# A change to a kernel

A Trainium2 kernel in raw Bass. Each change is traced through the code before it is run; then its result is given, and at the end why.

## The inputs

The reference program's inputs, by name, type and shape:

~~~text
L0_attn_x: float32 [16, 512, 128]
L0_attn_wave_w: float32 [16, 128]
L0_attn_wave_b: float32 [16]
L0_attn_kernel_w: float32 [512, 128]
L0_attn_kernel_b: float32 [512]
L0_attn_out_w: float32 [128, 128]
L0_ffn_w12: float32 [8, 512, 128]
L0_ffn_w3: float32 [8, 128, 256]
L0_ffn_gate_w: float32 [8, 128]
L0_c: float32 [16, 128]
L0_wmod: float32 [128, 768]
~~~

## The kernel

This version passes the check below. Parts that the changes do not touch are left out, as marked.

~~~python
import concourse.bass as bass
from concourse import mybir
from contextlib import ExitStack
B, L, C = 16, 512, 128
HEADS, D, TAPS, BINS = 8, 16, 32, 64
P = 128
RES = 8
HP = 64
PAIRS = B // 2
NJ = L // P
TILES = RES * HEADS
NR = PAIRS * RES
NT = PAIRS * TILES
# ... lines 14 to 16 left out
EDGES = BINS - 1
KALL = HEADS * PADK
ROWS = 32
# ... lines 20 to 23 left out
SCALE = 2.0 ** 27
GATE = 2.0 ** 90
EXPERTS, FF = 8, 256
HALVES = FF // P
TOP = 2
ASSIGNED = TOP * B * L
# ... lines 30 to 35 stand in the diff
EPS = 1e-5
MAX_FREQ, MIN_FREQ = 16.0, 1.0
def unit_order():
    order = [("ht", 0, 0), ("ht", 0, 1)] + [("ptt", 0, n) for n in range(4)] + [("count", 0), ("dl", 0, 0), ("dl", 0, 1)]
    for T in range(NT):
# ... lines 41 to 48 left out
        if h >= 6 and r == 3 and i:
            order.append(("h2", i - 1, h - 6))
        if h >= 6 and i + 1 < PAIRS:
            order += {2: [("ht", i + 1, h - 6)], 4: [("ptt", i + 1, h - 6)], 5: [("ptt", i + 1, h - 4)], 6: [("dl", i + 1, h - 6)]}.get(r, [])
    return order + [("h2", PAIRS - 1, 0), ("h2", PAIRS - 1, 1)]
def side_order():
    order = [("wave", 0), ("bins", 0), ("bins", 1)]
    for T in range(NT):
# ... lines 57 to 85 left out
def build(nc, x, wave_wT, wave_b, kern_wT, kern_b, out_wT, w12T, w3T, gateT, cT, wmod,
# ... lines 87 to 89 left out
    def rows(ap, extra):
        return bass.AP(ap.tensor, ap.offset, [list(ap.ap[0])] + [list(e) for e in extra])
# ... lines 92 to 100 left out
    slots = nc.dram_tensor("slot_scratch", [EXPERTS * CAP + SPARE * P, ROW], fp32, kind="Internal")
    yscr = nc.dram_tensor("y_scratch", [ASSIGNED + (EXPERTS + SPARE) * P, C], fp32, kind="Internal")
    ctx = ExitStack()
    with ctx:
        def sb(name, shape, dt=fp32):
            return ctx.enter_context(nc.sbuf_tensor(name, shape, dt))
# ... lines 107 to 113 left out
        tokpos = sb("tokpos", [P, RES + 1])
        ident = sb("ident", [P, P])
        identb = sb("identb", [P, P], bf16)
        iota = sb("iota", [P, EXPERTS])
# ... lines 118 to 128 left out
        mb = sb("mb", [P, 6, C])
        mb1 = sb("mb1", [P, 2, C])
        stats = sb("stats", [P, 2, RES, 6])
        mv = sb("mv", [P, 2, RES, 2])
        var = sb("var", [P, 2, RES])
        rstd = sb("rstd", [P, 2, RES])
# ... lines 135 to 163 left out
        hrow = sb("hrow", [P, TOP, RES, ROW])
        xo = sb("xo", [P, RES, C])
# ... lines 166 to 177 left out
        idrow = sb("idrow", [P, TOP, RES])
        trash = sb("trash", [P, EXPERTS + SPARE])
        tiles = sb("tiles", [P, SLOT_TILES + 1])
        rk = sb("rk", [P, RES + 1, EXPERTS])
        first = sb("first", [P, EXPERTS])
# ... lines 183 to 185 left out
        spots = sb("spots", [P, TOP, RES])
        spotu = sb("spotu", [P, TOP * RES], u32)
        padu = sb("padu", [P, EXPERTS], u32)
        fill = sb("fill", [P, EXPERTS])
        filli = sb("filli", [P, EXPERTS], i32)
        fillt = sb("fillt", [P, EXPERTS], i32)
        ntile = sb("ntile", [P, EXPERTS])
        upto = sb("upto", [P, 2, EXPERTS])
        hop = sb("hop", [P, EXPERTS])
# ... lines 195 to 200 stand in the diff
        flat = kn[:, :, :, :].rearrange("p s h k -> p (s h k)")
        wm = flat[:, 0:6 * C]
        stage = att[:, :, :].rearrange("p a n -> p (a n)")
        stages = [stage[:, 0:1024], stage[:, 1024:1536], stage[:, 1536:1536 + QUAD * EDGES]]
        zeros = flat[:, QUAD * 512:QUAD * 512 + KALL]
        w12 = flat[:, 0:EXPERTS * 2 * FF]
        w3 = hgr[:, PAIRS % 2, :]
        xt = dl[:, :, :, :, :].rearrange("p s j h k -> p (s j h k)")[:, 0:XRING * ROW].rearrange("p (s n) -> p s n", s=XRING)
        zrow = att[:, :, :].rearrange("p a n -> p (a n)")[:, 0:EXPERTS * ROW].rearrange("p (e n) -> p e n", n=ROW)
        xT = ee[:, 0, 0:2 * P].rearrange("p (s n) -> p s n", s=2)
        sh = ee[:, 1, :].rearrange("p (s n) -> p s n", s=2)
        hid = aw[:, 0, 0:512].rearrange("p (s n) -> p s n", s=2)
        hidT = aw[:, 1, 0:512].rearrange("p (s n) -> p s n", s=2)
        yrow = aw[:, 2, 0:YRING * P].rearrange("p (s n) -> p s n", s=YRING)
        idu = sb("idu", [P, XRING], u32)
        y1 = att[:, 0:4, :].rearrange("p a n -> p (a n)").rearrange("p (s n) -> p s n", s=2)
        y2 = att[:, 4:8, :].rearrange("p a n -> p (a n)").rearrange("p (s n) -> p s n", s=2)
        xm = [xc[:, 0, :], xc[:, 1, :], xc[:, 2, :]] + [ht[:, n, :, :].rearrange("p r t -> p (r t)") for n in range(2)]
        xm += [t[:, :, :].rearrange("p r c -> p (r c)") for t in (hx, h2t, xo)]
        gbm = yt[:, 0:RES // 2, :].rearrange("p r n -> p (r n)").rearrange("p (f c) -> p f c", c=C)
# ... lines 221 to 227 stand in the diff
        s_stage = [sem(f"stage_loaded{n}") for n in range(3)]
        s_in, s_late, s_kw = sem("modulation_inputs_loaded"), sem("late_consts_loaded"), sem("k_weights_scaled")
        s_fm, s_mp = sem("first_modulation_ready"), sem("first_modulation_on_rows")
        s_xl, s_rs1, s_rs2, s_h = sem("x_loaded"), sem("first_deviation"), sem("second_deviation"), sem("h_ready")
        s_c1, s_c2 = sem("first_centred"), sem("second_centred")
        s_in1, s_in2 = sem("first_inverse_ready"), sem("second_inverse_ready")
# ... lines 234 to 245 left out
        s_ga, s_ow, s_xo, s_gc, s_sc = sem("gains_loaded"), sem("out_weights_scaled"), sem("x_new"), sem("h2_ready"), sem("scores_read")
        s_oh, s_gd, s_tg, s_gate = (sem("choice_masks"), sem("score_gap"), sem("gap_tanh"),
                                           sem("gates_in_rows"))
        s_sd = sem("side_product")
        s_kept, s_m1, s_ch, s_pch = sem("pair_kept"), sem("first_modulation_loaded"), sem("dve_step"), sem("pool_step")
        s_rk, s_hk, s_slot, s_scat = sem("ranks_read"), sem("rows_ready"), sem("spots_ready"), sem("rows_scattered")
        s_w, s_spare, s_pad2, s_tab = sem("expert_weights_loaded"), sem("spare_filled"), sem("pad_spots_ready"), sem("tile_table_ready")
        s_pads = [sem(f"pads_scattered{e}") for e in range(EXPERTS)]
        s_zrow = sem("zero_rows_ready")
        s_xt = [sem(f"slots_loaded{n}") for n in range(XRING)]
        s_xp, s_xe, s_hp, s_si, s_hid = sem("slots_turned"), sem("slots_evicted"), sem("hidden_product"), sem("silu_ready"), sem("hidden_ready")
        s_up, s_ue, s_zp, s_ze, s_idu = sem("hidden_turned"), sem("hidden_evicted"), sem("expert_product"), sem("expert_rows"), sem("targets_ready")
# ... lines 258 to 274 left out
        def _(sp):
# ... lines 276 to 296 left out
            for n in range(SPARE):
                sp.dma_start(slots[EXPERTS * CAP + n * P:EXPERTS * CAP + n * P + P, :], hrow[:, 0, n, :]).then_inc(s_spare, 16)
# ... lines 299 to 315 left out
            def modulation_in(i):
# ... lines 317 to 319 left out
                for b in range(2):
                    sp.dma_start(mb[HP * b:HP * b + HP, :, :].rearrange("p a c -> p (a c)"), row[b]).then_inc(s_modld, 16)
            def gains_in(i):
                if i:
                    sp.wait_ge(s_ow, i)
                for b in range(2):
                    sp.dma_start(gab[:, b, :], bass.AP(modscr, (2 * i + b) * 6 * C + 2 * C, [[0, P], [1, C]])).then_inc(s_ga, 16)
# ... lines 327 to 356 left out
            def kept_out(i):
                sp.wait_ge(s_xo, 2 * i + 2)
                sp.dma_start(xscr[i, :, :], xo[:, :, :].rearrange("p r c -> p (r c)")).then_inc(s_kept, 16)
# ... lines 360 to 369 left out
            for i in range(PAIRS):
                for r in range(RES):
# ... lines 372 to 376 left out
                    if r == 1 and i:
                        kept_out(i - 1)
# ... lines 379 to 391 left out
                        bins_in(R + 2)
            sp.wait_ge(s_kf, NR)
            sp.wait_ge(s_kd, NR)
# ... lines 395 to 407 stand in the diff
                at = spots_of[j % 4]
                if j >= XRING:
                    sp.wait_ge(s_ze, j - XRING + 1)
                    sp.wait_ge(s_idu, j - XRING + 1)
                sp.dma_start(xt[:, s, :], slots[bass.ds(at, P), :]).then_inc(s_xt[s], 16)
# ... lines 413 to 418 left out
            def fetch(f, s):
                for k, dst in enumerate((y1, y2)):
                    o = (k * PAIRS + f) * RES * P
                    sp.dma_start(dst[:, s, :], yscr[o:o + RES * P, :].rearrange("(p r) c -> p (r c)", r=RES)).then_inc(s_xf[s], 16)
            def store(f):
                sp.wait_ge(s_o, f + 1)
# ... lines 425 to 432 stand in the diff
            for n in range(YRING):
                sp.wait_ge(s_ys[n], 16 * len(range(n, SLOT_TILES, YRING)))
            fetch(0, 0)
# ... lines 436 to 443 left out
        def _(pool):
# ... lines 445 to 453 left out
            def step(ins):
                steps_done[0] += 1
                ins.then_inc(s_pch, 1)
                pool.wait_ge(s_pch, steps_done[0])
            def polished(which, i):
                pool.wait_ge(s_rs1 if which == 0 else s_rs2, i + 1)
# ... lines 460 to 466 left out
                pool.tensor_scalar(shift[:, which, :], t, -1.0, None, ALU.mult).then_inc(s_in1 if which == 0 else s_in2, 1)
# ... lines 468 to 472 left out
            def first_norm(i, half):
                pool.wait_ge(s_c1, RES * (i - 1) + RES // 2 * (half + 1))
# ... lines 475 to 478 left out
            def second_norm(i, half):
                pool.wait_ge(s_c2, RES * i + RES // 2 * (half + 1))
                last = modulated(hrow[:, 0, :, 0:C], mb[:, 4, :], mb[:, 3, :], half)
                if half:
                    last.then_inc(s_gc, 1)
            def out_weights(i):
# ... lines 485 to 487 left out
                pool.tensor_tensor(owg[:, :, :].rearrange("p (b g) c -> p b g c", b=2), ow[:, :, :].rearrange("p (b g) c -> p b g c", b=2),
                                   rows(gab[:, 0, :], [[C, 2], [0, HALF], [1, C]]), ALU.mult).then_inc(s_ow, 1)
            def rows_kept(i):
                pool.wait_ge(s_gc, i + 1)
                pool.tensor_copy(hrow[:, 1, :, 0:C], hrow[:, 0, :, 0:C])
                pool.tensor_scalar(hrow[:, :, :, C], idrow[:, :, :], float(i * RES * P), None, ALU.add).then_inc(s_hk, 1)
            def gates(i):
                pool.wait_ge(s_tg, i + 1)
                pool.tensor_scalar(hrow[:, 0, :, C + 1], tg[:, :], 0.5, 0.5, ALU.mult, ALU.add)
                pool.tensor_scalar(hrow[:, 1, :, C + 1], tg[:, :], -0.5, 0.5, ALU.mult, ALU.add).then_inc(s_gate, 1)
            def scattered(i, r, pace):
                pool.wait_ge(s_aw, pace)
                if r == 0:
                    pool.wait_ge(s_slot, i + 1)
                    pool.wait_ge(s_hk, i + 1)
                    pool.wait_ge(s_gate, i + 1)
                for k in range(TOP):
                    pool.indirect_dma_start(out=slots[:, :], out_offset=bass.IndirectOffsetOnAxis(ap=spotu[:, k * RES + r:k * RES + r + 1], axis=0),
                                            in_=hrow[:, k, r, :], in_offset=None).then_inc(s_scat, 16)
# ... lines 507 to 538 left out
            def edge_terms(R):
# ... lines 540 to 544 left out
                pool.tensor_tensor(kr[:, R % 2, :], kr[:, R % 2, :], kd[:, R % 2, :], ALU.mult).then_inc(s_kr, 1)
            def ends(R):
                k = kn[:, R % KRING, :, :]
                pool.wait_ge(s_eld[R % 2], 16 * (R // 2 + 1))
                pool.tensor_scalar(ka[:, R % 2, :, 0], k[:, :, LO], TAPS * SCALE, None, ALU.mult).then_inc(s_kf, 1)
# ... lines 550 to 554 left out
            pool.tensor_copy(identb[:, :], ident[:, :]).then_inc(s_set, 1)
# ... lines 556 to 561 left out
            pool.tensor_copy(hrow[:, 0, 0:SPARE, C], trash[:, EXPERTS:EXPERTS + SPARE]).then_inc(s_zrow, 1)
# ... lines 563 to 569 left out
            for i in range(PAIRS):
                last, more = i - 1, i + 1 < PAIRS
                for r in range(RES):
# ... lines 573 to 595 left out
                    if r == 0:
                        if more:
                            polished(0, i + 1)
                        if i >= 2:
                            scattered(i - 2, 6, R * HEADS + 6)
                    if r == 1 and i:
                        polished(1, last)
                    if r == 1 and more:
# ... lines 604 to 607 left out
                    if r == 3:
                        if more:
                            params(i + 1)
                        if i:
                            rows_kept(last)
                    if r == 5 and i:
                        scattered(last, 0, R * HEADS + 5)
                    if r == 6 and i:
                        scattered(last, 2, R * HEADS + 5)
                    if r == 7 and i:
# ... lines 618 to 638 stand in the diff
                pool.indirect_dma_start(out=yscr[:, :], out_offset=bass.IndirectOffsetOnAxis(ap=idu[:, s:s + 1], axis=0),
                                        in_=yrow[:, y, :], in_offset=None).then_inc(s_ys[y], 16)
        @block.scalar
        def _(act):
# ... lines 643 to 645 left out
            for n in range(2):
                act.activation(mod[:, n * 384:n * 384 + 384], ps[n][0:B, 0:384], ACT.Copy).then_inc(s_silu, 1)
            act.wait_ge(s_stage[0], 16)
            act.activation(cn[:, :, :].rearrange("p q n -> p (q n)"), stages[0], ACT.Copy).then_inc(s_cast, 1)
            def h_turned(i, n):
                act.wait_ge(s_at, UNIT["ht", i, n] + 1)
                act.activation(ht[:, i % 2, 4 * n:4 * n + 4, :].rearrange("p r t -> p (r t)"), ps_t[UNIT["ht", i, n] % 2][:, :], ACT.Copy).then_inc(s_ev, 1)
            def centred(which, i, r):
                if r == 0:
                    act.wait_ge(s_in2 if which else s_in1, i + 1)
                    if which and i:
                        act.wait_ge(s_scat, 16 * TOP * RES * i)
                    elif which:
# ... lines 659 to 662 left out
                src = xo[:, r, :] if which else xc[:, i % 3, r * C:r * C + C].rearrange("p (h d) -> p h d", d=D)
                dst = hrow[:, 0, r, 0:C] if which else by_head(hx[:, r, :])
                act.activation(dst, src, ACT.Identity, bias=shift[:, which, r:r + 1], scale=rstd[:, which, r:r + 1]).then_inc(s_c2 if which else s_c1, 1)
            def waves(i):
                act.wait_ge(s_wv, i + 1)
                act.activation(freq[:, :, :], rows(wv[:, 0, 0:1], [[2, TILES]]), ACT.Tanh, scale=0.5)
                act.activation(rows(x3[:, 0, 2:3], [[3, TILES]]), rows(wv[:, 0, 1:2], [[2, TILES]]), ACT.Tanh).then_inc(s_tanh, 1)
            def params_turned(i, n):
                act.wait_ge(s_at, UNIT["ptt", i, n] + 1)
                act.activation(ptt[:, i % 2, 4 * n:4 * n + 4, :].rearrange("p r t -> p (r t)"), ps_t[UNIT["ptt", i, n] % 2][:, :], ACT.Copy).then_inc(s_ev, 1)
            def steps_turned(i, b):
                act.wait_ge(s_at, UNIT["dl", i, b] + 1)
                act.activation(dl[:, i % 2, :, :, D * b:D * b + D], ps_t[UNIT["dl", i, b] % 2][:, :].rearrange("p (j d h) -> p j h d", h=HEADS, d=D),
                               ACT.Copy).then_inc(s_ev, 1)
            def h2_turned(i, n):
                act.wait_ge(s_at, UNIT["h2", i, n] + 1)
                act.activation(h2t[:, 4 * n:4 * n + 4, :].rearrange("p r t -> p (r t)"), ps_t[UNIT["h2", i, n] % 2][:, :], ACT.Copy).then_inc(s_ev, 1)
            def gap_tanh(i):
                act.wait_ge(s_gd, i + 1)
                if i:
                    act.wait_ge(s_gate, i)
                act.activation(tg[:, :], gd[:, :], ACT.Tanh, scale=0.5).then_inc(s_tg, 1)
            def counted(R):
                act.wait_ge(s_at, UNIT["count", R] + 1)
                if R >= 2:
                    act.wait_ge(s_kr, R - 1)
                act.activation(en[:, R % 2, :], ps_t[UNIT["count", R] % 2][:, 0:HEADS * EDGES], ACT.Identity, scale=SCALE).then_inc(s_ev, 1)
            def gap(T):
# ... lines 691 to 694 left out
                act.activation(ps_s[T % BANKS][:, :], ps_s[T % BANKS][:, :], ACT.Relu, scale=f27[:, i % 2, r, h:h + 1]).then_inc(s_e, 1)
            def tile_evicted(T):
# ... lines 697 to 700 left out
                act.activation(att[:, h, :], ps_t[UNIT["tile", T] % 2][:, :], ACT.Copy).then_inc(s_ev, 1)
            def edge_evicted(R, g):
# ... lines 703 to 705 left out
                act.activation(att[:, HEADS + g, :], ps_t[UNIT["edge", R, g] % 2][:, :], ACT.Copy).then_inc(s_ev, 1)
            def copied(R):
# ... lines 708 to 711 left out
                act.activation(yt[:, r, :], ps_y[:, 0:HALF * P], ACT.Copy).then_inc(s_yy, 1)
# ... lines 713 to 722 left out
            for T in range(NT):
                i, R, r, h = T // TILES, T // HEADS, T // HEADS % RES, T % HEADS
                last, more = i - 1, i + 1 < PAIRS
# ... lines 726 to 729 left out
                if h == 1 and R + 1 < NR:
                    counted(R + 1)
# ... lines 732 to 737 left out
                if i:
                    if 1 <= h + RES * (r - 2) <= RES:
                        centred(1, last, h + RES * (r - 2) - 1)
                    if r == 3 and h >= 6:
                        h2_turned(last, h - 6)
                    if (r, h) == (4, 5):
                        gap_tanh(last)
                if more:
# ... lines 746 to 751 left out
                    if r == 4 and h >= 6:
                        params_turned(i + 1, h - 6)
                    if r == 5 and h >= 6:
                        params_turned(i + 1, h - 4)
# ... lines 756 to 764 stand in the diff
                    act.wait_ge(s_hid, j - 1)
                act.activation(sh[:, j % 2, :], ps_h[j % 2][:, 0:FF], ACT.Silu).then_inc(s_si, 1)
            def hidden_out(j):
# ... lines 768 to 780 stand in the diff
                    silu(j + 1)
# ... lines 782 to 787 stand in the diff
            pe.wait_ge(s_silu, 1)
            for n in range(2):
                nc.tensor.matmul(ps[n][0:B, 0:384], cs[:, :], wm[:, n * 384:n * 384 + 384], start=True, stop=True).then_inc(s_modps, 1)
            pe.wait_ge(s_fm, 1)
            for b in range(2):
                last = nc.tensor.matmul(side[HP * b:HP * b + HP, 0:2 * C], rows(ident[0:B, b:b + 1], [[0, HP]]), mod[:, 0:2 * C], start=True, stop=True)
# ... lines 794 to 805 left out
            def aside(*tag):
# ... lines 807 to 809 left out
                if u:
# ... lines 811 to 813 left out
                    elif old[0] == "rank":
                        pe.wait_ge(s_rk, old[1] + 1)
                    elif old[0] == "out":
                        pe.wait_ge(s_xo, 2 * old[1] + old[2] + 1)
                    elif old[0] == "gate":
                        pe.wait_ge(s_sc, old[1] + 1)
# ... lines 820 to 829 left out
            def h2_turned(i, n):
                if n == 0:
                    pe.wait_ge(s_gc, i + 1)
                bank = unit("h2", i, n)
                for r in range(4):
                    last = nc.tensor.transpose(bank[:, r * P:r * P + P], hrow[:, 0, 4 * n + r, 0:C], ident[:, :])
                last.then_inc(s_at, 1)
# ... lines 837 to 933 left out
            def scores(i):
                pe.wait_ge(s_ev, EVICTION["h2", i, 1])
                if i == 0:
                    pe.wait_ge(s_late, NLATE)
                bank = aside("gate", i)
                for r in range(RES):
                    last = nc.tensor.matmul(bank[:, r * 8:r * 8 + 8], h2t[:, r, :], gw[:, :], start=True, stop=True)
                last.then_inc(s_sd, 1)
            def ranks(i):
                pe.wait_ge(s_oh, i + 1)
                bank = aside("rank", i)
                nc.tensor.matmul(bank[:, 0:(RES + 1) * EXPERTS], tri[:, 0, :], both[:, :, :].rearrange("p r e -> p (r e)"), start=True, stop=False)
                for r in range(RES):
                    n = RES - r
                    last = nc.tensor.matmul(bank[:, (r + 1) * EXPERTS:(RES + 1) * EXPERTS], tri[:, 1, :],
                                            rows(both[:, r, 0:1], [[0, n], [1, EXPERTS]]), start=False, stop=(r == RES - 1))
                last.then_inc(s_sd, 1)
# ... lines 951 to 966 left out
            for T in range(NT):
                i, R, r, h = T // TILES, T // HEADS, T // HEADS % RES, T % HEADS
                last, more = i - 1, i + 1 < PAIRS
# ... lines 970 to 992 left out
                if i:
                    if (r, h) == (0, 7):
                        outputs(last, 1)
                    if r == 3 and h >= 6:
                        h2_turned(last, h - 6)
                    if (r, h) == (4, 1):
                        scores(last)
                    if (r, h) == (5, 1):
                        ranks(last)
                if more:
# ... lines 1003 to 1010 left out
                    if r == 6 and h >= 6:
                        steps_turned(i + 1, h - 6)
                if (r, h) == (6, 1):
# ... lines 1014 to 1028 stand in the diff
                    pe.wait_ge(s_hid, j - 1)
# ... lines 1030 to 1053 stand in the diff
                                                                                min_val=0, max_val=EXPERTS - 1)[1]
                if j + 2 < SLOT_TILES:
                    slots_turned(j + 2)
                if 0 <= j + 1 < SLOT_TILES:
                    hidden(j + 1)
                if 0 <= j < SLOT_TILES:
                    hidden_turned(j)
                if 0 <= j - 1 < SLOT_TILES:
                    second(j - 1)
        @block.vector
        def _(dve):
            n = [0]
            base = [0]
            def link(ins):
                n[0] += 1
                ins.then_inc(s_ch, 1)
                dve.wait_ge(s_ch, base[0] + n[0])
            def fence():
                nc.vector.memset(cell[:, :], 0.0)
            def spread(which, src, n):
                for r in range(4 * n, 4 * n + 4):
                    ins = nc.vector.bn_stats(stats[:, which, r, :], src[:, r * C:r * C + C])
                link(ins)
            def deviation(which, done):
                fence()
                for r in range(RES):
                    ins = nc.vector.bn_aggr(mv[:, which, r, :], stats[:, which, r, :])
                link(ins)
                nc.vector.tensor_tensor(var[:, which, :], rows(mv[:, which, 0, 1:2], [[2, RES]]), tiny[:, :], ALU.add).then_inc(done, 1)
# ... lines 1083 to 1096 left out
            nc.vector.tensor_scalar(mod[:, C:2 * C], mod[:, C:2 * C], 1.0, None, ALU.add).then_inc(s_fm, 1)
            dve.wait_ge(s_in1, 1)
            for r in range(RES):
                ins = nc.vector.tensor_scalar(by_head(hx[:, r, :]), xc[:, 0, r * C:r * C + C].rearrange("p (h d) -> p h d", d=D), mv[:, 0, r, 0:1], rstd[:, 0, r:r + 1], ALU.subtract, ALU.mult)
# ... lines 1101 to 1103 left out
            nc.vector.tensor_tensor(hx[:, :, :], hx[:, :, :], rows(side[:, 0:1], [[0, RES], [1, C]]), ALU.add).then_inc(s_h, 1)
            dve.wait_ge(s_silu, 3)
            link(nc.vector.tensor_scalar(mod[:, 4 * C:5 * C], mod[:, 4 * C:5 * C], 1.0, None, ALU.add))
            for a in (2, 5):
# ... lines 1108 to 1112 left out
                nc.vector.tensor_tensor(g, msign[:, :], mabs[:, :], ALU.mult).then_inc(s_mod, 1)
# ... lines 1114 to 1116 left out
            nc.vector.tensor_scalar(kbias[:, :], kbias[:, :], 1 / SCALE, None, ALU.mult).then_inc(s_kw, 1)
            dve.wait_ge(s_late, NLATE)
            link(nc.vector.tensor_scalar(first[:, :], iota[:, :], float(CAP), None, ALU.mult))
            def ranks_read(i):
                dve.wait_ge(s_sd, SIDE["rank", i] + 1)
                link(nc.vector.tensor_copy(rk[:, :, :].rearrange("p r e -> p (r e)"), side[:, 0:(RES + 1) * EXPERTS]))
                nc.vector.memset(cell[:, :], 0.0).then_inc(s_rk, 1)
            def spotted(i, part):
                if part == 0:
                    link(nc.vector.tensor_tensor(spot[:, :, :], rk[:, 0:RES, :], rows(first[:, :], [[0, RES], [1, EXPERTS]]), ALU.add))
                    nc.vector.tensor_tensor(first[:, :], first[:, :], rk[:, RES, :], ALU.add)
                    nc.vector.tensor_tensor(spot1[:, :, :], oh1[:, :, :], spot[:, :, :], ALU.mult)
                    link(nc.vector.tensor_tensor(spot2[:, :, :], oh2[:, :, :], spot[:, :, :], ALU.mult))
                else:
                    nc.vector.reduce_sum(spots[:, 0, :], spot1[:, :, :], AX.X)
                    link(nc.vector.reduce_sum(spots[:, 1, :], spot2[:, :, :], AX.X))
                    if i:
                        dve.wait_ge(s_scat, 16 * TOP * RES * i)
                    nc.vector.tensor_copy(spotu[:, :], spots[:, :, :].rearrange("p k r -> p (k r)")).then_inc(s_slot, 1)
            def waves(i):
                dve.wait_ge(s_sd, SIDE["wave", i] + 1)
                nc.vector.tensor_tensor(wv[:, :, :], side[:, 0:RES * 16].rearrange("p (r w) -> p r w", w=16),
                                        rows(wbias[:, :], [[0, RES], [1, 2 * HEADS]]), ALU.add).then_inc(s_wv, 1)
            def periods(i):
                dve.wait_ge(s_tanh, i + 1)
                half = (MAX_FREQ - MIN_FREQ) / 2
                f = freq[:, :, :].rearrange("p r h -> p (r h)")
                link(nc.vector.scalar_tensor_tensor(f, f, half, middle[:, :], ALU.mult, ALU.add))
                nc.vector.reciprocal(rows(x3[:, 0, 0:1], [[3, TILES]]), f).then_inc(s_fa, 1)
            def binned(R):
# ... lines 1147 to 1151 left out
                nc.vector.tensor_tensor(kn[:, R % KRING, :, LO:LO + BINS], side[:, :].rearrange("p (h k) -> p h k", k=BINS),
                                        kbias[:, :].rearrange("p (h k) -> p h k", k=BINS), ALU.add).then_inc(s_kn, 1)
            def weighted(T):
# ... lines 1155 to 1163 left out
                for a, b, o in ((0, r, 0), (r, RES, 1)):
                    if a < b:
                        ins = nc.vector.scalar_tensor_tensor(dst[:, a:b, :], src[:, a:b, :], -TAPS * SCALE,
                                                             rows(ks[:, R % 2, h, o:o + 1], [[0, b - a], [1, HP]]), ALU.max, ALU.mult)
                ins.then_inc(s_aw, 1)
# ... lines 1169 to 1174 left out
            def new_x(i, n):
                dve.wait_ge(s_sd, SIDE["out", i, n] + 1)
                if i:
                    dve.wait_ge(s_kept, 16 * i)
                nc.vector.tensor_tensor(xo[:, 4 * n:4 * n + 4, :].rearrange("p r c -> p (r c)"), side[:, :],
                                        xc[:, i % 3, 4 * n * C:4 * n * C + 4 * C], ALU.add).then_inc(s_xo, 1)
            def scores(i):
                dve.wait_ge(s_sd, SIDE["gate", i] + 1)
                link(nc.vector.tensor_copy(sc[:, :, :], side[:, 0:RES * 8].rearrange("p (r e) -> p r e", e=8)))
                nc.vector.memset(cell[:, :], 0.0).then_inc(s_sc, 1)
                for r in range(RES):
                    ins = nc.vector.max(top[:, r, :], sc[:, r, :])
                link(ins)
            def choices(i):
                fence()
                for r in range(RES):
                    ins = nc.vector.max_index(topi[:, r, :], top[:, r, :], sc[:, r, :])
                link(ins)
                if i:
                    dve.wait_ge(s_tg, i)
                nc.vector.tensor_tensor(gd[:, :], rows(top[:, 0, 0:1], [[8, RES]]), rows(top[:, 0, 1:2], [[8, RES]]), ALU.subtract).then_inc(s_gd, 1)
            def masks(i):
                link(nc.vector.tensor_copy(topf[:, :, :], topi[:, :, :]))
                it = rows(iota[:, :], [[0, RES], [1, EXPERTS]])
# ... lines 1199 to 1204 stand in the diff
            binned(1)
            for T in range(2):
                weighted(T)
            for T in range(NT):
                i, R, r, h = T // TILES, T // HEADS, T // HEADS % RES, T % HEADS
                last, more = i - 1, i + 1 < PAIRS
                if T + 2 < NT:
# ... lines 1212 to 1216 left out
                if more:
# ... lines 1218 to 1227 left out
                if i:
# ... lines 1229 to 1234 left out
                    if (r, h) == (4, 2):
                        scores(last)
                    if (r, h) == (4, 4):
                        choices(last)
                    if (r, h) == (4, 5):
                        masks(last)
                    if (r, h) == (5, 2):
                        ranks_read(last)
                    if (r, h) == (5, 3):
# ... lines 1244 to 1249 stand in the diff
                    second_spread(i, 0)
            i = PAIRS - 1
# ... lines 1252 to 1300 stand in the diff
                    dve.wait_ge(s_up, j - 1)
                nc.vector.tensor_tensor(hid[:, j % 2, :], sh[:, j % 2, :], ps_h[j % 2][:, FF:2 * FF], ALU.mult).then_inc(s_hid, 1)
            def targets(j):
                s = j % XRING
                dve.wait_ge(s_xt[s], 16 * (j // XRING + 1))
                if j >= XRING:
                    dve.wait_ge(s_ys[j % YRING], 16 * ((j - XRING) // YRING + 1))
                nc.vector.tensor_copy(idu[:, s:s + 1], xt[:, s, C:C + 1]).then_inc(s_idu, 1)
# ... lines 1309 to 1311 left out
            for j in range(SLOT_TILES):
                if j + 2 < SLOT_TILES:
                    slots_out(j + 2)
# ... lines 1315 to 1320 stand in the diff
                dve.wait_ge(s_xf[s], 32 * (f // 2 + 1))
                if f >= 2:
                    dve.wait_ge(s_out[s], 16 * (f // 2))
                link(nc.vector.tensor_tensor(xf[:, s, :], y1[:, s, :], y2[:, s, :], ALU.add))
                link(nc.vector.tensor_tensor(xf[:, s, :].rearrange("p (r c) -> p r c", c=C), xf[:, s, :].rearrange("p (r c) -> p r c", c=C),
                                             rows(gbm[:, f, :], [[0, RES], [1, C]]), ALU.mult))
                nc.vector.tensor_tensor(xf[:, s, :], xf[:, s, :], xm[f], ALU.add).then_inc(s_o, 1)
def kernel(**inputs):
# ... lines 1329 to 1342 left out
    ends = np.zeros((ROWS, EDGES))
# ... lines 1344 to 1390 left out
    data, args = {}, []
# ... lines 1392 to 1399 left out
~~~

## The check

Each version is built for the chip and then run in the instruction-level simulator with its race detector on. The run must end, and the outputs must be finite and agree with the reference within bounds. A version can fail by a data race, a semaphore race, a deadlock, NaN or inf, wrong values, a read of memory that it has not written, or a refusal by the build. The simulator fills memory that was never written with NaN and refuses most reads of bytes that still belong to an earlier tile. The race detector takes semaphore waits and drains, with what follows from them, as order. Queue order serves between TensorE's matmuls and transposes, except in the row-tile case below; on another engine it does not order a compute instruction's write after an earlier compute instruction's read, whatever the distance. It also counts as data races, when nothing orders them, two engines on one PSUM bank and 32-partition quadrant, reads included; two matmuls from different row tiles of one tiling mode into one bank and quadrant; and two Pool instructions in which different Q7 cores both read or both write the same 16 partitions, the cores being counted from each operand's start partition. A wait on an engine's compute instruction covers its earlier compute instructions. Most reads of SBUF or PSUM bytes last written under another tensor's name are refused, padding included.

## Change 1, to the kernel above

~~~diff
--- before.py
+++ after.py
@@ -30,6 +30,7 @@
 CAP = B * L + P
 SLOT_TILES = ASSIGNED // P + EXPERTS - 1
 SPARE = EXPERTS - 1
+EARLY = 104
 ROW = C + 2
 XRING = 12
 YRING = 4
@@ -195,6 +196,8 @@
         past = sb("past", [P, SLOT_TILES + 1])
         which = sb("which", [P, SLOT_TILES + 1])
         where = sb("where", [P, SLOT_TILES + 1])
+        early = sb("early", [P, EXPERTS + 1])
+        taken = sb("taken", [P, EXPERTS + 1])
         whichi = sb("whichi", [P, SLOT_TILES + 1], i32)
         wherei = sb("wherei", [P, SLOT_TILES + 1], i32)
         cell = sb("cell", [P, 1])
@@ -221,7 +224,7 @@
         xf = ka[:, :, :, :].rearrange("p s h k -> p s (h k)")
         ps = [pb(f"ps{n}") for n in range(8)]
         ps_s, ps_t, ps_y, side = ps[0:BANKS], ps[4:6], ps[6], ps[7]
-        ps_x, ps_h, ps_u, ps_z = ps[0:2], ps[2:4], ps[4:6], ps[6:8]
+        ps_x, ps_u, ps_h, ps_z = ps[0], ps[1], ps[2:4], ps[6]
         s_const, s_mod, s_modst, s_modld = sem("consts_loaded"), sem("mod_done"), sem("mod_stored"), sem("mod_loaded")
         s_silu, s_modps, s_zero = sem("silu_done"), sem("mod_product"), sem("edges_zeroed")
         s_cast, s_set = sem("const_cast"), sem("setup_done")
@@ -395,13 +398,9 @@
             sp.dma_start(w12, w12T).then_inc(s_w, 16)
             sp.wait_ge(s_y, 2 * HALF * NR)
             sp.dma_start(w3.rearrange("p (k c) -> p k c", c=C), w3T.rearrange("k p c -> p k c")).then_inc(s_w, 16)
-            kept_out(PAIRS - 1)
-            sp.wait_ge(s_kept, 16 * PAIRS)
             spots_of = [None] * 4
             def slots_in(j):
                 s = j % XRING
-                if j < EXPERTS:
-                    sp.wait_ge(s_pads[j], 16)
                 if j % 4 == 0:
                     spots_of[:] = nc.values_load_multi_w_load_instructions(wherei[0:1, j:j + 4], engines=(mybir.EngineType.SP,),
                                                                            min_val=0, max_val=EXPERTS * CAP + (SPARE - 1) * P)[1]
@@ -425,8 +424,18 @@
                 sp.dma_start(oflat[f, :, :], xf[:, f % 2, :]).then_inc(s_out[f % 2], 16)
             sp.wait_ge(s_tab, 1)
             sp.wait_ge(s_spare, 16 * SPARE)
-            sp.wait_ge(s_scat, 16 * TOP * RES * PAIRS)
+            sp.wait_ge(s_scat, 16 * TOP * RES * (PAIRS - 1))
             for j in range(SLOT_TILES):
+                if j == XRING:
+                    kept_out(PAIRS - 1)
+                if j == 2 * XRING:
+                    sp.wait_ge(s_kept, 16 * PAIRS)
+                    sp.wait_ge(s_sc, PAIRS)
+                if j == EARLY:
+                    sp.wait_ge(s_tab, 2)
+                    sp.wait_ge(s_scat, 16 * TOP * RES * PAIRS)
+                    for e in range(EXPERTS):
+                        sp.wait_ge(s_pads[e], 16)
                 slots_in(j)
                 if j >= 2 * XRING and j - 2 * XRING < PAIRS:
                     kept_in(j - 2 * XRING)
@@ -618,21 +627,34 @@
                         scattered(last, 4, R * HEADS + 5)
             i = PAIRS - 1
             for r in range(5, RES):
-                scattered(i - 1, r, NT)
+                scattered(i - 1, r, NT - 2 * (RES - r))
             polished(1, i)
             pool.wait_ge(s_yy, NR)
             pool.memset(zrow[:, :, 0:C], 0.0)
             pool.memset(zrow[:, :, C + 1:ROW], 0.0)
             step(pool.tensor_copy(zrow[:, :, C], trash[:, 0:EXPERTS]))
-            rows_kept(i)
-            gates(i)
-            for r in range(RES):
-                scattered(i, r, NT)
-            pool.wait_ge(s_pad2, 1)
-            for e in range(EXPERTS):
+            def last_scattered(n):
+                r, k = n // TOP, n % TOP
+                if n == 0:
+                    pool.wait_ge(s_slot, i + 1)
+                    pool.wait_ge(s_hk, i + 1)
+                    pool.wait_ge(s_gate, i + 1)
+                pool.indirect_dma_start(out=slots[:, :], out_offset=bass.IndirectOffsetOnAxis(ap=spotu[:, k * RES + r:k * RES + r + 1], axis=0),
+                                        in_=hrow[:, k, r, :], in_offset=None).then_inc(s_scat, 16)
+            def pads_out(e):
+                if e == 0:
+                    pool.wait_ge(s_pad2, 1)
                 pool.indirect_dma_start(out=slots[:, :], out_offset=bass.IndirectOffsetOnAxis(ap=padu[:, e:e + 1], axis=0),
                                         in_=zrow[:, e, :], in_offset=None).then_inc(s_pads[e], 16)
             for j in range(SLOT_TILES):
+                if j == 5:
+                    rows_kept(i)
+                if j == 12:
+                    gates(i)
+                if 17 <= j < 17 + TOP * RES:
+                    last_scattered(j - 17)
+                if 33 <= j < 33 + EXPERTS:
+                    pads_out(j - 33)
                 s, y = j % XRING, j % YRING
                 pool.wait_ge(s_ze, j + 1)
                 pool.wait_ge(s_idu, j + 1)
@@ -756,9 +778,6 @@
                     if r == 6 and h >= 6:
                         steps_turned(i + 1, h - 6)
             copied(NR - 1)
-            for n in range(2):
-                h2_turned(PAIRS - 1, n)
-            gap_tanh(PAIRS - 1)
             def silu(j):
                 act.wait_ge(s_hp, j + 1)
                 if j >= 2:
@@ -768,13 +787,13 @@
                 act.wait_ge(s_up, j + 1)
                 if j >= 2:
                     act.wait_ge(s_zp, j - 1)
-                act.activation(hidT[:, j % 2, :], ps_u[j % 2][:, 0:FF], ACT.Copy).then_inc(s_ue, 1)
+                act.activation(hidT[:, j % 2, :], ps_u[:, 0:FF], ACT.Copy).then_inc(s_ue, 1)
             def rows_out(j):
                 s, y = j % XRING, j % YRING
                 act.wait_ge(s_zp, j + 1)
                 if j >= YRING:
                     act.wait_ge(s_ys[y], 16 * (j // YRING))
-                act.activation(yrow[:, y, :], ps_z[j % 2][:, 0:C], ACT.Identity, scale=xt[:, s, C + 1:C + 2]).then_inc(s_ze, 1)
+                act.activation(yrow[:, y, :], ps_z[:, 0:C], ACT.Identity, scale=xt[:, s, C + 1:C + 2]).then_inc(s_ze, 1)
             silu(0)
             for j in range(SLOT_TILES):
                 if j + 1 < SLOT_TILES:
@@ -782,6 +801,10 @@
                 hidden_out(j)
                 if j:
                     rows_out(j - 1)
+                if j in (6, 7):
+                    h2_turned(PAIRS - 1, j - 6)
+                if j == 11:
+                    gap_tanh(PAIRS - 1)
             rows_out(SLOT_TILES - 1)
         @block.tensor
         def _(pe):
@@ -1014,15 +1037,11 @@
                     outputs(i, 0)
             weigh(NR - 1, 1)
             outputs(PAIRS - 1, 1)
-            for n in range(2):
-                h2_turned(PAIRS - 1, n)
-            scores(PAIRS - 1)
-            ranks(PAIRS - 1)
             def slots_turned(j):
                 pe.wait_ge(s_xt[j % XRING], 16 * (j // XRING + 1))
-                if j >= 2:
-                    pe.wait_ge(s_xe, j - 1)
-                nc.tensor.transpose(ps_x[j % 2][:, 0:P], xt[:, j % XRING, 0:C], ident[:, :]).then_inc(s_xp, 1)
+                if j >= 1:
+                    pe.wait_ge(s_xe, j)
+                nc.tensor.transpose(ps_x[:, 0:P], xt[:, j % XRING, 0:C], ident[:, :]).then_inc(s_xp, 1)
             def hidden(j):
                 pe.wait_ge(s_xe, j + 1)
                 if j >= 2:
@@ -1030,24 +1049,31 @@
                 nc.tensor.matmul(ps_h[j % 2][:, :], xT[:, j % 2, :], w12[:, bass.ds(experts[j % 8] * (2 * FF), 2 * FF)], start=True, stop=True).then_inc(s_hp, 1)
             def hidden_turned(j):
                 pe.wait_ge(s_hid, j + 1)
-                if j >= 2:
-                    pe.wait_ge(s_ue, j - 1)
+                if j >= 1:
+                    pe.wait_ge(s_ue, j)
                 for k in range(HALVES):
-                    last = nc.tensor.transpose(ps_u[j % 2][:, k * P:k * P + P], hid[:, j % 2, k * P:k * P + P], ident[:, :])
+                    last = nc.tensor.transpose(ps_u[:, k * P:k * P + P], hid[:, j % 2, k * P:k * P + P], ident[:, :])
                 last.then_inc(s_up, 1)
             def second(j):
                 pe.wait_ge(s_ue, j + 1)
-                if j >= 2:
-                    pe.wait_ge(s_ze, j - 1)
+                if j >= 1:
+                    pe.wait_ge(s_ze, j)
                 for k in range(HALVES):
-                    last = nc.tensor.matmul(ps_z[j % 2][:, 0:C], hidT[:, j % 2, k * P:k * P + P], w3[:, bass.ds(experts[j % 8] * (HALVES * C) + k * C, C)],
+                    last = nc.tensor.matmul(ps_z[:, 0:C], hidT[:, j % 2, k * P:k * P + P], w3[:, bass.ds(experts[j % 8] * (HALVES * C) + k * C, C)],
                                             start=(k == 0), stop=(k == HALVES - 1))
                 last.then_inc(s_zp, 1)
             experts = [None] * 8
             pe.wait_ge(s_tab, 1)
             pe.wait_ge(s_w, 32)
-            pe.wait_ge(s_rk, PAIRS)
             for j in range(-2, SLOT_TILES + 1):
+                if j in (6, 7):
+                    h2_turned(PAIRS - 1, j - 6)
+                if j == 9:
+                    scores(PAIRS - 1)
+                if j == 13:
+                    ranks(PAIRS - 1)
+                if j + 2 == EARLY:
+                    pe.wait_ge(s_tab, 2)
                 if (j + 2) % 4 == 0 and j + 2 < SLOT_TILES:
                     n = (j + 2) % 8
                     experts[n:n + 4] = nc.values_load_multi_w_load_instructions(whichi[0:1, j + 2:j + 6], engines=(mybir.EngineType.PE,),
@@ -1199,6 +1225,44 @@
                 nc.vector.tensor_tensor(oh1[:, :, :], it, rows(topf[:, 0, 0:1], [[8, RES], [0, EXPERTS]]), ALU.is_equal)
                 link(nc.vector.tensor_tensor(oh2[:, :, :], it, rows(topf[:, 0, 1:2], [[8, RES], [0, EXPERTS]]), ALU.is_equal))
                 nc.vector.tensor_tensor(both[:, 0:RES, :], oh1[:, :, :], oh2[:, :, :], ALU.add).then_inc(s_oh, 1)
+            def counted(more):
+                link(nc.vector.scalar_tensor_tensor(filli[:, :], iota[:, :], -float(CAP), first[:, :], ALU.mult, ALU.add))
+                link(nc.vector.tensor_scalar(fill[:, :], filli[:, :], float(more), None, ALU.add))
+                link(nc.vector.tensor_copy(fillt[:, :], fill[:, :]))
+                link(nc.vector.tensor_scalar(filli[:, :], fillt[:, :], 7, None, ALU.arith_shift_right))
+                link(nc.vector.tensor_copy(ntile[:, :], filli[:, :]))
+            def summed():
+                link(nc.vector.tensor_copy(upto[:, 0, :], ntile[:, :]))
+                for k, d in enumerate((1, 2, 4)):
+                    a, b = upto[:, k % 2, :], upto[:, 1 - k % 2, :]
+                    nc.vector.tensor_copy(b[:, 0:d], a[:, 0:d])
+                    link(nc.vector.tensor_tensor(b[:, d:EXPERTS], a[:, d:EXPERTS], a[:, 0:EXPERTS - d], ALU.add))
+            def hops():
+                link(nc.vector.tensor_scalar(hop[:, :], ntile[:, :], -float(P), float(CAP), ALU.mult, ALU.add))
+            def early_taken():
+                nc.vector.memset(early[:, 0:1], 0.0)
+                link(nc.vector.memset(taken[:, EXPERTS:EXPERTS + 1], 0.0))
+                link(nc.vector.tensor_scalar(early[:, 1:EXPERTS + 1], upto[:, 1, :], float(EARLY), None, ALU.min))
+                link(nc.vector.tensor_tensor(taken[:, 0:EXPERTS], early[:, 1:EXPERTS + 1], early[:, 0:EXPERTS], ALU.subtract))
+            def late_counted():
+                link(nc.vector.tensor_tensor(ntile[:, :], ntile[:, :], taken[:, 0:EXPERTS], ALU.subtract))
+            def late_hops():
+                hops()
+                link(nc.vector.tensor_tensor(past[:, 0:EXPERTS], taken[:, 1:EXPERTS + 1], taken[:, 0:EXPERTS], ALU.subtract))
+                link(nc.vector.scalar_tensor_tensor(hop[:, :], past[:, 0:EXPERTS], float(P), hop[:, :], ALU.mult, ALU.add))
+            def places(a, b):
+                link(nc.vector.tensor_scalar(where[:, a:b], tiles[:, 0:b - a], float(P), None, ALU.mult))
+                if a:
+                    link(nc.vector.scalar_tensor_tensor(where[:, a:b], rows(taken[:, 0:1], [[0, b - a]]), float(P), where[:, a:b], ALU.mult, ALU.add))
+                link(nc.vector.memset(which[:, a:b], 0.0))
+            def passed(a, b, e):
+                link(nc.vector.tensor_scalar(past[:, 0:b - a], tiles[:, 0:b - a], upto[:, 1, e:e + 1], None, ALU.is_ge))
+                nc.vector.scalar_tensor_tensor(where[:, a:b], past[:, 0:b - a], hop[:, e:e + 1], where[:, a:b], ALU.mult, ALU.add)
+                link(nc.vector.tensor_tensor(which[:, a:b], which[:, a:b], past[:, 0:b - a], ALU.add))
+            def table_set(a, b):
+                link(nc.vector.tensor_scalar(which[:, a:b], which[:, a:b], float(EXPERTS - 1), None, ALU.min))
+                nc.vector.tensor_copy(whichi[:, a:b], which[:, a:b])
+                nc.vector.tensor_copy(wherei[:, a:b], where[:, a:b]).then_inc(s_tab, 1)
             waves(0)
             periods(0)
             binned(0)
@@ -1244,6 +1308,20 @@
                         spotted(last, 0)
                     if (r, h) == (5, 4):
                         spotted(last, 1)
+                if i == PAIRS - 1:
+                    if (r, h) == (6, 0):
+                        counted(0)
+                    if (r, h) == (6, 1):
+                        summed()
+                    if (r, h) == (6, 2):
+                        hops()
+                        early_taken()
+                    if (r, h) == (6, 3):
+                        places(0, EARLY)
+                    if (r, h) in ((6, 4), (6, 5), (6, 6), (6, 7), (7, 0), (7, 1), (7, 2), (7, 3)):
+                        passed(0, EARLY, RES * (r - 6) + h - 4)
+                    if (r, h) == (7, 4):
+                        table_set(0, EARLY)
                 if (r, h) == (6, 2):
                     new_x(i, 0)
                 if (r, h) == (7, 5):
@@ -1252,49 +1330,28 @@
             new_x(i, 1)
             second_spread(i, 1)
             deviation(1, s_rs2)
-            dve.wait_ge(s_in2, PAIRS)
-            dve.wait_ge(s_scat, 16 * TOP * RES * i)
-            dve.wait_ge(s_gate, i)
             h2 = hrow[:, 0, :, 0:C]
-            for r in range(RES):
-                ins = nc.vector.tensor_scalar(h2[:, r, :], xo[:, r, :], mv[:, 1, r, 0:1], rstd[:, 1, r:r + 1], ALU.subtract, ALU.mult)
-            link(ins)
-            link(nc.vector.tensor_tensor(h2, h2, rows(mb[:, 4, :], [[0, RES], [1, C]]), ALU.mult))
-            nc.vector.tensor_tensor(h2, h2, rows(mb[:, 3, :], [[0, RES], [1, C]]), ALU.add).then_inc(s_gc, 1)
-            scores(i)
-            choices(i)
-            masks(i)
-            ranks_read(i)
-            spotted(i, 0)
-            spotted(i, 1)
-            link(nc.vector.tensor_scalar(fill[:, :], first[:, :], tokpos[:, RES:RES + 1], None, ALU.add))
-            nc.vector.tensor_copy(padu[:, :], fill[:, :]).then_inc(s_pad2, 1)
-            link(nc.vector.scalar_tensor_tensor(filli[:, :], iota[:, :], -float(CAP), first[:, :], ALU.mult, ALU.add))
-            link(nc.vector.tensor_scalar(fill[:, :], filli[:, :], float(P - 1), None, ALU.add))
-            link(nc.vector.tensor_copy(fillt[:, :], fill[:, :]))
-            link(nc.vector.tensor_scalar(filli[:, :], fillt[:, :], 7, None, ALU.arith_shift_right))
-            link(nc.vector.tensor_copy(ntile[:, :], filli[:, :]))
-            link(nc.vector.tensor_copy(upto[:, 0, :], ntile[:, :]))
-            for k, d in enumerate((1, 2, 4)):
-                a, b = upto[:, k % 2, :], upto[:, 1 - k % 2, :]
-                nc.vector.tensor_copy(b[:, 0:d], a[:, 0:d])
-                link(nc.vector.tensor_tensor(b[:, d:EXPERTS], a[:, d:EXPERTS], a[:, 0:EXPERTS - d], ALU.add))
-            ends = upto[:, 1, :]
-            link(nc.vector.tensor_scalar(hop[:, :], ntile[:, :], -float(P), float(CAP), ALU.mult, ALU.add))
-            nc.vector.tensor_scalar(where[:, :], tiles[:, :], float(P), None, ALU.mult)
-            link(nc.vector.memset(which[:, :], 0.0))
-            for e in range(EXPERTS):
-                link(nc.vector.tensor_scalar(past[:, :], tiles[:, :], ends[:, e:e + 1], None, ALU.is_ge))
-                nc.vector.scalar_tensor_tensor(where[:, :], past[:, :], hop[:, e:e + 1], where[:, :], ALU.mult, ALU.add)
-                link(nc.vector.tensor_tensor(which[:, :], which[:, :], past[:, :], ALU.add))
-            link(nc.vector.tensor_scalar(which[:, :], which[:, :], float(EXPERTS - 1), None, ALU.min))
-            link(nc.vector.tensor_copy(whichi[:, :], which[:, :]))
-            nc.vector.tensor_copy(wherei[:, :], where[:, :]).then_inc(s_tab, 1)
+            def last_centred(half):
+                if half == 0:
+                    dve.wait_ge(s_in2, PAIRS)
+                    dve.wait_ge(s_scat, 16 * TOP * RES * i)
+                    dve.wait_ge(s_gate, i)
+                for r in range(4 * half, 4 * half + 4):
+                    ins = nc.vector.tensor_scalar(h2[:, r, :], xo[:, r, :], mv[:, 1, r, 0:1], rstd[:, 1, r:r + 1], ALU.subtract, ALU.mult)
+                link(ins)
+            def last_scaled():
+                link(nc.vector.tensor_tensor(h2, h2, rows(mb[:, 4, :], [[0, RES], [1, C]]), ALU.mult))
+            def last_shifted():
+                nc.vector.tensor_tensor(h2, h2, rows(mb[:, 3, :], [[0, RES], [1, C]]), ALU.add).then_inc(s_gc, 1)
+            def last_fills():
+                link(nc.vector.tensor_scalar(fill[:, :], first[:, :], tokpos[:, RES:RES + 1], None, ALU.add))
+                nc.vector.tensor_copy(padu[:, :], fill[:, :]).then_inc(s_pad2, 1)
+                counted(P - 1)
             def slots_out(j):
                 dve.wait_ge(s_xp, j + 1)
                 if j >= 2:
                     dve.wait_ge(s_hp, j - 1)
-                nc.vector.tensor_copy(xT[:, j % 2, :], ps_x[j % 2][:, 0:P]).then_inc(s_xe, 1)
+                nc.vector.tensor_copy(xT[:, j % 2, :], ps_x[:, 0:P]).then_inc(s_xe, 1)
             def hidden(j):
                 dve.wait_ge(s_si, j + 1)
                 if j >= 2:
@@ -1315,6 +1372,34 @@
                 if j + 1 < SLOT_TILES:
                     hidden(j + 1)
                 targets(j)
+                if j in (1, 2):
+                    last_centred(j - 1)
+                if j == 3:
+                    last_scaled()
+                if j == 4:
+                    last_shifted()
+                if j == 9:
+                    scores(i)
+                if j == 10:
+                    choices(i)
+                if j == 11:
+                    masks(i)
+                if j == 13:
+                    ranks_read(i)
+                if j in (14, 15):
+                    spotted(i, j - 14)
+                if j == 16:
+                    last_fills()
+                if j == 17:
+                    late_counted()
+                    summed()
+                if j == 18:
+                    late_hops()
+                    places(EARLY, SLOT_TILES + 1)
+                if 19 <= j < 19 + EXPERTS:
+                    passed(EARLY, SLOT_TILES + 1, j - 19)
+                if j == 27:
+                    table_set(EARLY, SLOT_TILES + 1)
             dve.wait_ge(s_xm, 16 * (3 * PAIRS - 1))
             for f in range(PAIRS):
                 s = f % 2
~~~

### Trace

1. Hunks.
- `EARLY = 104`; `SLOT_TILES` = 16384/128 + 7 = 135.
- New SBUF `early`, `taken`, [128, 9] fp32.
- Banks: `ps_x` = ps0, `ps_u` = ps1, `ps_h` = ps2..3, `ps_z` = ps6; ps4, ps5, ps7 remain `ps_t` and `side`.
- SP: `kept_out(7)`, the `s_kept` wait and the per-tile `s_pads` waits leave their place; the `s_scat` wait drops to 256·7 = 1792; new actions at j = 12, 24, 104.
- Pool: pace `NT - 2*(RES - r)`; `rows_kept`, `gates`, last scatters and pads move into the slot loop at j = 5, 12, 17..32, 33..40.
- ACT: `h2_turned` at j = 6, 7; `gap_tanh` at j = 11; single `ps_u`, `ps_z`.
- PE: waits tightened; `s_rk` wait removed; `h2_turned`, `scores`, `ranks` at j = 6, 7, 9, 13; `s_tab` ≥ 2 at j = 102.
- DVE: table code split into helpers; early table at i = 7, (6,0)..(7,4); last-pair work at j = 1..27.

2. Single banks. `slots_turned(j)` waits `s_xe` ≥ j, the DVE copy of tile j−1 out of ps0. `hidden_turned(j)` waits `s_ue` ≥ j; `second(j)` waits `s_ze` ≥ j. Each writer waits for the previous reader of its bank. Progress: PE trip j needs `slots_out(j+1)`, run in DVE trip j−1, and `rows_out(j-2)`, run in ACT trip j−1. No cycle.

3. Removed `pe.wait_ge(s_rk, PAIRS)`: does the expert phase hit attention banks still in use? PE's first expert instruction `slots_turned(0)` writes ps0, a `ps_s` bank, after `s_xt[0]` ≥ 16. SP issued that load after `s_kf`, `s_kd` ≥ NR and `s_y` ≥ 2·HALF·NR. PE has also run `weigh(NR-1,1)` and `outputs(7,1)`, which consume the weighted tiles and `yt`; their wait lines are left out. `ps_z` = `ps_y`: `second(0)` waits `s_ue` ≥ 1 from ACT, issued after `copied(NR - 1)`, so covered. ps7 is no longer an expert bank.

4. Aliased SBUF. `sh` lies in `ee`, `xT` in `ee[:,0]`, `hid`, `hidT`, `yrow` in `aw`, `xt` in `dl`. DVE writes `xT`, `hid` after `new_x(7,1)`, which waits for the output product, after all PE reads of `aw`. ACT's `silu(0)` waits `s_hp` ≥ 1 from PE, later than those reads. `xt` loads wait behind `s_y`; PE's `weigh` matmuls reading `dl` precede it in PE order. Outside `sh` and `xT`, `ee` has no reader.

5. Early table values. At i = 7, `first` was updated by `spotted(6,0)` at (5,3), so it holds pairs 0..6: 14336 rows. `counted(0)` gives floor(count/128); the sum is at least 112 − 7 = 105 when any remainder exists, never below 104, so tiles 0..103 are all full. `places(0,104)`, eight `passed` calls with e = 0..3 at (6,4..7) and 8 + h − 4 = 4..7 at (7,0..3). `where` for tile j in expert e: 128j + Σ(CAP − 128·ntile), correct. Late: `ntile − taken`; `where` starts at `taken[0]·128`; hop = CAP − 128·late + 128·(taken[e+1] − taken[e]) lands at (e+1)·CAP + 128·taken[e+1]. After e = 7, `taken[8]` = 0 gives 8·CAP, the spare rows. Late tiles at most 135 − 104 = 31; columns 104..135 filled, so the load `wherei[0:1,132:136]` is written. `past[:,0:8]` in `late_hops` is linked before reuse. The arithmetic agrees.

6. Same-engine hazards in the helpers. `places` now links `where` itself. `table_set`: the `whichi` copy is unlinked, but the `s_tab` increment on the later copy covers it. Late writes touch columns 104.. only; early register loads read up to column 103 (SP j = 100, PE j+2 = 100). SP waits `s_tab` ≥ 2 at j = 104 before the load; PE at j = 102 likewise. `last_fills` writes `fill` linked, `padu` copy reads `fill` unlinked, then `counted`: first link writes `filli` and waits on `s_ch`, which covers the earlier `padu` copy, before `fill` is rewritten. Closed by that link. `ranks_read` ends with an unlinked memset; its copy is linked.

7. `slots` in DRAM: early loads are in flight while pair 7 scatters. Early tiles read only rows below 128·taken ≤ count(0..6); pair 7 writes rows from count(0..6) upward; pads start at the final fill. The row sets are disjoint. The scatter names `out=slots[:, :]`; whether the detector takes the indexed rows or the whole pattern is not stated in the Trainium skill. The passing code has many scatters onto `slots[:, :]` and `yscr[:, :]` in flight together without waits between them, which only passes with per-row tracking of indirect writes, so disjoint rows carry this step.

8. `s_scat` waits. SP and DVE wait 1792. Can pair 7's increments meet it? `last_scattered(0)` waits `s_slot` ≥ 8, raised in `spotted(7,1)` after DVE's own wait for 1792. SP's wait precedes all its slot loads; Pool at j = 17 has waited `s_ze` ≥ 17, downstream of them. Ordered. The pace change only loosens `s_aw` (506, 508, 510); data waits were taken at r = 0. Calls (6,0),(6,2),(6,4) in the loop and 5..7 after: the neighbours at lines left out cover r = 1, 3.

9. Deadlock chain. DVE `last_centred(0)` at j = 1 needs `s_in2` ≥ 8 (`polished(1,7)`, before Pool's loop, needs `s_rs2` from before DVE's loop). Pool then waits `s_yy` ≥ NR, ACT before its loop. `s_gc` = 8 at DVE j = 4; Pool j = 5 and PE j = 6 wait for it; DVE trips ≤ 4 need PE trips ≤ 4 only. ACT `h2_turned` at end of trip 6 needs PE start of trip 6. PE j = 9 `scores` needs ACT trip 7. DVE `scores` end of trip 9, `choices` 10, `masks` 11; ACT `gap_tanh` end of 11 needs DVE 10; Pool `gates` at j = 12; ACT `rows_out(j)` waits `s_ys` of j−4, earlier Pool trips. PE `ranks` at 13 needs DVE 11. Pool j = 17 needs DVE 15; DVE `targets(15)` needs only scatter 3. Pool j = 33 needs DVE 16. SP j = 24 waits `s_sc` ≥ 8 (DVE 9) with tiles 0..23 already issued. SP j = 104 needs Pool j = 40. All run forward.

10. `kept_in` overwriting `xm` buffers (`xc`, `ht`, `hx`, `h2t`; not `xo`) from j = 24. `xo` is read by `kept_out` (`s_kept` ≥ 128), `new_x` and `last_centred`; `h2t` by PE `scores`. `s_sc` ≥ 8 follows DVE's `last_centred` and the wait on the score product, so it orders both. `s_kept`: `kept_out(7)` waits `s_xo` ≥ 16, after `new_x(7,·)` waited 112. `mb` rows 3, 4 are unchanged readers; `gbm` in `yt` is loaded in left-out lines.

11. `hrow`: DVE rewrites `h2` after `s_scat` 1792 and `s_gate` ≥ 7; PE's pair-6 transposes are covered through `scores(6)`. `zrow` over `att` keeps its `s_yy` wait; `fetch` into `y1`, `y2` over `att` follows SP's `s_pads` waits at j = 104.

12. Weighing. No certain fault appears in the printed lines. The riskiest new access is the early `slots[bass.ds(at, P), :]` load beside pair 7's scatters, closed by `counted(0)` flooring and `min` with `EARLY`; second are the bank and alias handovers of steps 3 and 4, partly unseen. The forecast is a pass, with a data race as the main alternative.

Verdict before the run: it passes the check (chance of passing: 62 in 100).

### Result

The version passed the check.

## Why change 1 passed

A near version read memory that it had not written, or went out of bounds:

~~~text
RuntimeError: Attempt to read data for sbuf tensor wherei (id: 96) accessed memory that's partially uninitialized
~~~

From that version to this one:

~~~diff
--- before.py
+++ after.py
@@ -1396,9 +1396,9 @@
                 if j == 18:
                     late_hops()
-                    places(EARLY, SLOT_TILES)
+                    places(EARLY, SLOT_TILES + 1)
                 if 19 <= j < 19 + EXPERTS:
-                    passed(EARLY, SLOT_TILES, j - 19)
+                    passed(EARLY, SLOT_TILES + 1, j - 19)
                 if j == 27:
-                    table_set(EARLY, SLOT_TILES)
+                    table_set(EARLY, SLOT_TILES + 1)
             dve.wait_ge(s_xm, 16 * (3 * PAIRS - 1))
             for f in range(PAIRS):
~~~

The easiest place to break is the late tile table. `SLOT_TILES` is 16384/128 + 7 = 135, so slot tiles run 0..134, but the register loads take four columns at a time. SP's `wherei[0:1, j:j + 4]` at j = 132 reads columns 132..135, and PE's `whichi[0:1, j + 2:j + 6]` at j = 130 reads the same columns. Column 135 belongs to no tile, yet it is read.

The deciding rule comes from the message and the check: a register load of bytes never written is refused, even when the value goes unused. The kernel before the change wrote `wherei[:, :]` whole, all `SLOT_TILES + 1` columns. The change splits that write, so coverage now depends on the bounds. `table_set(0, EARLY)` writes 0..103, and `table_set(EARLY, SLOT_TILES + 1)` writes 104..135 from values formed by `places` and `passed` over the same range.

The near version ended all three at `SLOT_TILES`, leaving column 135 unwritten. Its message names `wherei` as partially uninitialized, and the only printed read of `wherei` that reaches column 135 is SP's load of columns 132..135. `whichi` has the same gap there (not run). On a chip a stale value would enter a register that no tile uses; the effect is not run.

The trace in hindsight. The forecast was right. Step 5 decided it: "columns 104..135 filled, so the load `wherei[0:1,132:136]` is written". It did not name PE's matching `whichi` load.

Step 5 is true, though loose, in "at least 112 − 7 = 105 when any remainder exists, never below 104": the remainders total a multiple of 128, at most 8·127 = 1016, hence at most 896, so the sum is never below 105. The conclusion stands. Step 10 is false in listing `new_x` as a reader of `xo`: `new_x` writes `xo` and reads `side` and `xc`. The ordering through `s_sc` ≥ 8 still covers it, since `new_x` comes earlier on DVE.

Steps 3, 4, 8 and 10 rested partly on left-out lines. Step 7 inferred per-row tracking of indirect writes from the passing code. The pass settles, for the simulator only, that the early `slots` loads and the bank and alias handovers raise no race.

To carry over. When a table that was written whole is split into column ranges, compare the union of the ranges with the widest read, including grouped loads such as `j:j + 4` that run past the last used index.
